# A change to a kernel

A Trainium2 kernel in raw Bass. Each change is traced through the code before it is run; then its result is given, and at the end why.

## The inputs

From the reference program:

~~~python
kernel_name = 'mk_perceiver_d1_seqx_r4_73dd31'
~~~

The reference program's inputs, by name, type and shape:

~~~text
x: float32 [1, 128, 512]
ctx_2048: float32 [1, 12544, 512]
mask_BxS2_ff1: float32 [1, 12544]
L0_xattn_Wq: float32 [512, 512]
L0_xattn_bq: float32 [512]
L0_xattn_Wk: float32 [512, 512]
L0_xattn_bk: float32 [512]
L0_xattn_Wv: float32 [512, 512]
L0_xattn_bv: float32 [512]
L0_xattn_Wqf: float32 [64, 32]
L0_xattn_Wkf: float32 [64, 32]
L0_xattn_Wo: float32 [512, 512]
L0_xattn_bo: float32 [512]
L0_attn_w_qkv: float32 [1536, 512]
L0_attn_w_swiglu: float32 [4096, 512]
L0_attn_w_out: float32 [512, 2048]
L0_ffn_w_router: float32 [2, 512]
L0_ffn_w_fc: float32 [2, 2048, 512]
L0_ffn_w_proj: float32 [2, 512, 2048]
~~~

## The kernel

This version passes the check below. Parts that the changes do not touch are left out, as marked.

~~~python
import concourse.bass as bass
from concourse import mybir
from contextlib import ExitStack
P = 128
D = 512
KC = D // P
NH = 16
HD = D // NH
FD = 64
NF = NH * FD
S_CTX = 12544
HALF = 256
CHUNK = 2 * HALF
TILES = CHUNK // P
NH_CTX = S_CTX // HALF
LAST = NH_CTX // 2
LAST_TILES = NH_CTX % 2 * (HALF // P)
NT = S_CTX // P
GRP = P // HD
GF = GRP * FD
NPAIR = NF // P
PAIR = 2 * HD
JOBS = 4
DFF = 2048
LN_EPS = 1e-5
RMS_EPS = 1.1920929e-07
DEN_EPS = 1e-8
CUM_EPS = 1e-6
GK, GQ, GV = 0, 1, 2
GG, GU, GD = (3, 5, 7, 10), (4, 6, 9, 11), (8, 12, 13, 14)
GF_, GP = (15, 16, 17, 19, 21, 23, 25, 27), (18, 20, 22, 24, 26, 28, 29, 30)
NG = 31
NG_EARLY = 4
SLOTS_EARLY = 7
RAWS, HIS = 11, 8
EARLY = SLOTS_EARLY * KC * D
PIECE = 1024
NPIECE = NG_EARLY * KC * D // PIECE
STAGE = EARLY - 8 * PIECE
BEFORE = [GK, GQ, GV]
SPLIT = [GG[0], GU[0], GG[1], GU[1], GG[2], GD[0], GU[2], GG[3], GU[3], GD[1], GD[2], *GF_[0:6], GP[3],
         GF_[6], GP[4], GF_[7], *GP[5:8]]
FIRST = 3
PIECES = [(g, h) for g in SPLIT for h in range(2)]
DOWNS = [0, 1, 2, *range(DFF // D + FIRST, 3 * DFF // D)]
def slot_of(g):
    return (g + 3) % RAWS
def perceiver_kernel(nc, x_in, ctx_in, mask_in, wq_in, bq_in, wk_in, bk_in, wv_in, bv_in, bdq_in, bdk_in,
                     bo_in, wo_in, wr_in, stream_in, ident_in, tri_in, out):
    f32, f32r = mybir.dt.float32, mybir.dt.float32r
    ALU, ACT, AX = mybir.AluOpType, mybir.ActivationFunctionType, mybir.AxisListType
    ctx = ExitStack()
    with ctx:
        def sb(name, shape, dt=f32, where=ctx):
            return where.enter_context(nc.sbuf_tensor(name, shape, dt))
        def sem(name):
            return ctx.enter_context(nc.semaphore(name))
# ... lines 58 to 80 left out
        ctx_raw = sb("ctx_raw", [P, KC, HALF], f32, phase)
        ctx_hi = sb("ctx_hi", [P, 2, KC, CHUNK], f32r, phase)
        ctx_lo = sb("ctx_lo", [P, 2, KC, CHUNK], f32r, phase)
        wv_hi = sb("wv_hi", [P, KC, D], f32r, phase)
        wv_lo = sb("wv_lo", [P, KC, D], f32r, phase)
        bd = sb("bd", [P, 2, P], f32r, phase)
        keys_2 = sb("keys_2", [P, 2, NPAIR, CHUNK], f32r, phase)
        fb = sb("fb", [P, 2, 2, P], f32, phase)
        kf = sb("kf", [P, 2, NPAIR, P], f32, phase)
# ... lines 90 to 116 left out
        def raw_slot(i):
            scope = ExitStack()
            raw_x.append(sb(f"raw{i}", [P, KC, D], f32, scope))
            scope.close()
            w_lo.append(sb(f"w_lo{i}", [P, KC, D], f32r))
# ... lines 122 to 129 left out
        def raw(g):
            r = slot_of(g)
            if r < SLOTS_EARLY:
                return early[:, r * KC * D:(r + 1) * KC * D].rearrange("p (k n) -> p k n", k=KC)
            return raw_x[r - SLOTS_EARLY][:, :, :]
        def low(g):
            return w_lo[slot_of(g)]
        def high(g):
            return w_lo[g] if g in BEFORE else w_hi[SPLIT.index(g) % HIS]
        wexp = kv_parts[:, 0:2, :, :].rearrange("p j x f -> p (j x f)")
        wval = kv_parts[:, 2:4, :, :].rearrange("p j x f -> p (j x f)")
        rcum = kv_parts[:, 4:6, :, :].rearrange("p j x f -> p (j x f)")
        def staged(at, n):
            return early[:, STAGE + at:STAGE + at + n]
# ... lines 144 to 152 left out
        def bank(name):
            return ctx.enter_context(nc.psum_tensor(name, [P, 512], f32))
# ... lines 155 to 157 left out
        kv_ps = ctx.enter_context(nc.psum_tensor("kv_ps", [P, NPAIR, 2, P], f32))
# ... lines 159 to 177 left out
        ctx_loaded = sem("ctx_loaded")
# ... lines 179 to 202 left out
        ctx_hi_ready = sem("ctx_hi_ready")
# ... lines 204 to 266 left out
        def wait_loaded(eng, g):
            r = slot_of(g)
            if g < NG_EARLY:
                eng.wait_ge(early_loaded, 16 * NPIECE)
            else:
                eng.wait_ge(slot_loaded[r], 16 * ((g + 3) // RAWS + (r >= SLOTS_EARLY)))
        def low_half(eng, g, h):
            eng.wait_ge(w_hi_ready, 2 * SPLIT.index(g) + h + 1)
            ks = slice(2 * h, 2 * h + 2)
            return eng.tensor_tensor(low(g)[:, ks, :], raw(g)[:, ks, :], high(g)[:, ks, :].bitcast(f32),
                                     ALU.subtract)
        block = ctx.enter_context(nc.Block())
        @block.sync
        def _(sp):
            def load_wk(i):
                sp.dma_start(wk_raw[:, wk_parts[i], :, :], wk_in[:, wk_parts[i], :, :]).then_inc(wk_loaded[i], 16)
# ... lines 283 to 293 left out
            def load_half(h):
                sp.wait_ge(ctx_lo_ready, 2 * h - 4)
                sp.dma_start(ctx_raw[:, :, :], ctx_in[h, :, :, :]).then_inc(ctx_loaded, 16)
# ... lines 297 to 314 left out
            def load_group(g):
                sp.dma_start(raw(g).rearrange("p (h k) n -> p h (k n)", h=2),
                             stream_in[2 * g:2 * g + 2, :, :].rearrange("h p f -> p h f")).then_inc(slot_loaded[slot_of(g)], 16)
# ... lines 318 to 326 left out
            for g in range(8, NG):
                sp.wait_ge(group_used, min(g - 7, 3) if g < 14 else g - 10)
                load_group(g)
            for b in range(2):
# ... lines 331 to 335 left out
        def _(pool):
# ... lines 337 to 339 left out
            def rstd(n, col, m):
                pool.wait_ge(var_ready, n)
                pool.tensor_tensor(stat[:, col:col + m], stat[:, col:col + m],
                                   half[:, 0:1].to_broadcast([P, m]), ALU.pow).then_inc(rstd_ready, 1)
            def split_ctx_low(g, s, t, raw=ctx_raw):
                pool.wait_ge(ctx_hi_ready, g - TILES + 1)
                cols = slice(t * P, (t + 1) * P)
                pool.tensor_tensor(ctx_lo[:, s, :, cols], raw[:, :, t % 2 * P:(t % 2 + 1) * P],
                                   ctx_hi[:, s, :, cols].bitcast(f32), ALU.subtract).then_inc(ctx_lo_ready, 1)
            def add_features(n, t, first=False):
                pool.wait_ge(kf_ready, n + 1)
                pool.wait_ge(consts_set, 3) if first else pool.wait_ge(ksum_added, n)
                pool.tensor_tensor(ksum_acc[:, :].rearrange("p (j f) -> p j f", f=P),
                                   ksum_acc[:, :].rearrange("p (j f) -> p j f", f=P), kf[:, t % 2, :, :], ALU.add)\
                    .then_inc(ksum_added, 1)
            def period(c, s, splits=TILES):
                n = TILES * c
                for t in range(TILES):
                    if t < splits:
                        split_ctx_low(n + 2 * TILES + t, s, t)
                    add_features(n + t, t)
# ... lines 361 to 367 left out
            for t in range(TILES):
                split_ctx_low(2 * TILES + t, 0, t)
                add_features(t, t, first=t == 0)
            with pool.Fori(1, LAST - 3, 2) as c:
                period(c, 1)
                period(c + 1, 0)
            period(LAST - 3, 1)
            period(LAST - 2, 0, splits=LAST_TILES)
            period(LAST - 1, 1, splits=0)
            pool.wait_ge(k_done, KC * (LAST + 1))
            pool.memset(kv_k[:, :, :], 0.0).then_inc(kv_zero, 1)
            pool.memset(ksum_k[:, :, :], 0.0).then_inc(kv_zero, 1)
            add_features(NT - 2, 0)
            pool.wait_ge(tail_small_loaded, 16 * 4)
            pool.wait_ge(den_left, 1)
            pool.tensor_tensor(att[:, :].rearrange("p (h e) -> p h e", h=NH),
                               bv[:, :].rearrange("p (h e) -> p h e", h=NH),
                               den[:, :].unsqueeze(2).to_broadcast([P, NH, HD]), ALU.mult).then_inc(bv_den_ready, 1)
            rstd(2, 8, 2)
            for i in range(2):
                pool.wait_ge(squares_ready, i + 1)
                pool.tensor_tensor(stat[:, 10 + i:11 + i], stat[:, 10 + i:11 + i], rms_eps[:, :], ALU.add)\
                    .then_inc(square_eps, 1)
                pool.wait_ge(square_eps, i + 1)
                pool.tensor_tensor(stat[:, 10 + i:11 + i], stat[:, 10 + i:11 + i], half[:, 0:1], ALU.pow)\
                    .then_inc(rms_ready, 1)
            z1 = gate[:, 0, :]
            pool.wait_ge(act_ready, 4)
            pool.tensor_scalar(z1, x1[:, :], stat[:, 6:7], stat[:, 8:9], ALU.subtract, ALU.mult).then_inc(z1_ready, 1)
            pool.wait_ge(z1_ready, 1)
            pool.tensor_tensor(x1[:, :], x1[:, :], z1, ALU.add).then_inc(x1_ready, 1)
            rstd(3, 8, 1)
        @block.scalar
        def _(act):
            act.wait_ge(consts_set, 1)
            act.activation(stat[:, 31:32], half[:, :], ACT.Copy)
            act.dma_start(bias_cols[:, 0:KC], bq_in).then_inc(bias_loaded, 16)
            act.dma_start(bias_cols[:, KC:2 * KC], bk_in).then_inc(bias_loaded, 16)
            act.dma_start(bdk, bdk_in).then_inc(bdk_loaded, 16)
            act.dma_start(bdq, bdq_in).then_inc(wq_loaded, 16)
            act.dma_start(mask[:, :], mask_in).then_inc(mask_loaded, 16)
            def split_ctx_high(h, s, t):
                act.wait_ge(ctx_loaded, 16 * (h - 2))
                split_tile_high(s, t)
            def split_tile_high(s, t, raw=ctx_raw):
                act.activation(ctx_hi[:, s, :, t * P:(t + 1) * P], raw[:, :, t % 2 * P:(t % 2 + 1) * P], ACT.Copy)\
                   .then_inc(ctx_hi_ready, 1)
            def keys_high(c, s, m, src, n):
                act.wait_ge(k_done, KC * c + m + 1)
                for h in range(2):
                    rows = slice(PAIR * h, PAIR * (h + 1))
                    act.activation(keys_2[rows, s, 2 * m + h, 0:n], src[rows, 0:n], ACT.Identity,
                                   bias=bias_cols[rows, KC + m:KC + m + 1]).then_inc(k_hi_ready, 1)
            def values_high(n, t, first, bank=v_bank):
                act.wait_ge(v_done, n + 1)
                if not first:
                    act.wait_ge(kv_done, n - 1)
                act.activation(v_2[:, t % 2, :, 0, :], bank[:, :].rearrange("p (j e) -> p j e", e=PAIR),
                               ACT.Copy).then_inc(v_hi_ready, 1)
            def features_share(n, i, first):
                job = JOBS * n + i
                act.wait_ge(f_done, job + 1)
                if not (first and i < 2):
                    act.wait_ge(fsum_ready, job - 1)
                act.activation(fb[:, i % 2, :, :], f_ps[i % 2][:, :].rearrange("p (j x f) -> p j x f", j=2, x=2)
                               [:, :, 1, :], ACT.Copy).then_inc(fb_ready, 1)
            def features_high(n, t):
                act.wait_ge(kf_ready, n + 1)
                act.activation(kf_2[:, t % 2, :, 0, :], kf[:, t % 2, :, :], ACT.Copy).then_inc(kf_hi_ready, 1)
            def features_high_half(t, b):
                act.wait_ge(kf_ready, NT - 1 if t == 0 else NT + b)
                js = slice(b * NPAIR // 2, (b + 1) * NPAIR // 2)
                act.activation(kf_2[:, t, js, 0, :], kf[:, t, js, :], ACT.Copy).then_inc(kf_hi_ready, 1)
            def tile(n, t, first=False, keys=(), splits=()):
                features_share(n, 0, first and t == 0)
                if not (first and t == 0):
                    features_high(n - 1, t - 1)
                features_share(n, 1, first and t == 0)
                values_high(n, t, first)
                for x in splits:
                    split_ctx_high(*x)
                features_share(n, 2, False)
                features_share(n, 3, False)
                for k in keys:
                    keys_high(*k)
            def tile_before_last(n, t):
                features_share(n, 0, False)
                features_high(n - 1, 1)
                for i in (1, 2):
                    features_share(n, i, False)
                values_high(n, t, False)
                features_share(n, 3, False)
            def tile_last(n, t):
                features_share(n, 0, False)
                features_high_half(0, 0)
                features_share(n, 1, False)
                features_high_half(0, 1)
                for i in (2, 3):
                    features_share(n, i, False)
                values_high(n, t, False, k_bank)
                for b in range(2):
                    features_high_half(1, b)
            def qkv_high(i):
                g, k = BEFORE[i // KC], i % KC
                act.activation(high(g)[:, k, :], raw(g)[:, k, :], ACT.Copy).then_inc(qkv_hi_ready, 1)
            def period(c, s, splits=TILES, keys=CHUNK, pieces=0):
                n = TILES * c
                for t in range(TILES):
                    tile(n + t, t, keys=((c + 1, 1 - s, t, k_bank, keys),),
                         splits=((2 * c + 4 + t // 2, s, t),) if t < splits else ())
                    if pieces:
                        qkv_high(TILES * (pieces - 1) + t)
            def split_wk_high(i):
                act.wait_ge(wk_loaded[i], 16)
                act.activation(wk_hi[:, wk_parts[i], :, :], wk_raw[:, wk_parts[i], :, :], ACT.Copy).then_inc(wk_hi_ready, 1)
            def split_ctx0_high(i):
                raw, ks, at = ctx0_parts[i]
                act.activation(ctx_hi[:, 0, ks, at:at + HALF], raw[:, ks, :], ACT.Copy).then_inc(ctx0_hi_ready, 1)
            split_wk_high(0)
            for i in range(2):
                act.wait_ge(ctxa_loaded[i], 16)
                split_ctx0_high(i)
            split_wk_high(1)
            split_wk_high(2)
            act.wait_ge(ctxb_loaded, 16)
            split_ctx0_high(2)
            split_ctx0_high(3)
            act.wait_ge(bdk_loaded, 16)
            act.activation(bd[:, 0, :], bdk, ACT.Copy).then_inc(bd_hi_ready, 1)
            act.wait_ge(bias_loaded, 32)
            for m in range(KC):
                keys_high(0, 0, m, k_first[m], CHUNK)
                if m == 0:
                    act.wait_ge(wv_loaded, 16)
                    act.activation(wv_hi[:, :, :], wv_raw, ACT.Copy).then_inc(wv_hi_ready, 1)
                if m == 1:
                    act.wait_ge(ctx_loaded, 16)
                    for t in (0, 1):
                        split_tile_high(1, t)
            act.wait_ge(ctx3_loaded, 16)
            for t in (2, 3):
                split_tile_high(1, t, ctx_raw_b)
            for t in range(TILES):
                tile(t, t, first=t < 2, keys=((1, 1, t, k_bank, CHUNK),), splits=((4 + t // 2, 0, t),))
            with act.Fori(1, LAST - 5, 2) as c:
                period(c, 1)
                period(c + 1, 0)
            act.wait_ge(early_loaded, 16 * NPIECE)
            period(LAST - 5, 1, pieces=1)
            period(LAST - 4, 0, pieces=2)
            period(LAST - 3, 1, pieces=3)
            period(LAST - 2, 0, splits=LAST_TILES)
            period(LAST - 1, 1, splits=0, keys=HALF)
            def weight_high(g):
                wait_loaded(act, g)
                if SPLIT.index(g) >= HIS:
                    act.wait_ge(group_used, SPLIT[SPLIT.index(g) - HIS] + 1)
                for h in range(2):
                    weight_half(g, h)
            def weight_half(g, h):
                ks = slice(2 * h, 2 * h + 2)
                act.activation(high(g)[:, ks, :], raw(g)[:, ks, :], ACT.Copy).then_inc(w_hi_ready, 1)
# ... lines 530 to 554 left out
            def turned_high(n):
                for b in range(2):
                    act.wait_ge(actT_done, 2 * n - 1 + b)
                    act.activation(act_hi[:, 2 * b:2 * b + 2, :], turn_ps[b][:, 0:2 * P].rearrange("p (k t) -> p k t", k=2),
                                   ACT.Copy).then_inc(act_hi_ready, 1)
            turned_high(2)
            act.wait_ge(tail_small_loaded, 16 * 4)
            act.activation(wr_2[:, :, 0:2], w_router[:, :, :], ACT.Copy).then_inc(wr_hi_ready, 1)
            act.wait_ge(group_used, GK + 1)
            act.activation(eq[:, :], k_ps[1], ACT.Square, scale=D ** -0.5, accum_out=stat[:, 10:11])\
               .then_inc(squares_ready, 1)
            act.wait_ge(rms_ready, 1)
            for cols in halves:
                act.activation(wexp[:, cols], k_ps[1][:, cols], ACT.Exp, scale=stat[:, 10:11]).then_inc(expk_ready, 1)
            act.wait_ge(group_used, GQ + 1)
            act.wait_ge(squares_ready, 1)
            act.activation(eq[:, :], k_ps[0], ACT.Square, scale=D ** -0.5, accum_out=stat[:, 11:12])\
               .then_inc(squares_ready, 1)
            act.activation(stat[:, 30:31], half[:, :], ACT.Sigmoid)
            act.wait_ge(squares_ready, 2)
            act.wait_ge(rms_ready, 2)
            act.activation(eq[:, :], k_ps[0], ACT.Sigmoid, scale=stat[:, 11:12]).then_inc(gateq_ready, 1)
            weight_high(GG[2])
            turned_high(3)
            weight_high(GD[0])
            def hidden_turned(n):
                act.wait_ge(hidT_done, n + 1)
                t = hid_hi[n % 2][:, :, :] if n in DOWNS else hid_T2[n % 2]
                act.activation(t, f_ps[n % 2][:, :].rearrange("p (k t) -> p k t", k=KC), ACT.Copy)\
                   .then_inc(hidT_ready, 1)
            nd = DFF // D
            for n in range(nd):
                act.wait_ge(group_used, GG[n] + 1)
                if n >= 2:
                    act.wait_ge(hid_ready, n - 1)
                if n == 0:
                    act.wait_ge(x1_ready, 1)
                act.activation(gate[:, n % 2, :], k_ps[n % 2], ACT.Sigmoid).then_inc(gateg_ready, 1)
                for g in ((GU[2], GG[3]), (), GD[2:3], GF_[1:2])[n]:
                    weight_high(g)
                if n:
                    hidden_turned(n - 1)
                for g in ((), (GU[3], GD[1]), GF_[0:1], ())[n]:
                    weight_high(g)
            hidden_turned(nd - 1)
            for g in GF_[2:4]:
                weight_high(g)
            turned_high(4)
            def expert_high(n):
                act.wait_ge(group_used, GF_[n] + 1)
                if n >= 2:
                    act.wait_ge(hid_ready, nd + n - 1)
                act.activation(gate[:, n % 2, :], k_ps[n % 2], ACT.Copy, scale=0.5)\
                   .then_inc(fc_half_ready, 1)
            act.wait_ge(logit_neg_ready, 1)
            act.activation(logit[:, 3:5], logit[:, 0:2], ACT.Exp, bias=logit[:, 2:3]).then_inc(expl_ready, 1)
            for n in range(2 * nd):
                expert_high(n)
                if n:
                    hidden_turned(nd + n - 1)
                for g in (GF_[4:5], GF_[5:6], GP[3:4], (GF_[6], GP[4]), GF_[7:8], GP[5:7], GP[7:8], ())[n]:
                    weight_high(g)
            hidden_turned(3 * nd - 1)
        @block.tensor
        def _(pe):
            def three(out_ps, st_hi, st_lo, mv_hi, mv_lo, start, stop, **kw):
                pe.matmul(out_ps, st_lo, mv_hi, start=start, stop=False, **kw)
                pe.matmul(out_ps, st_hi, mv_lo, start=False, stop=False, **kw)
                return pe.matmul(out_ps, st_hi, mv_hi, start=False, stop=stop, **kw)
            def keys_0(m, b, first=False):
                cols = slice(b * HALF, (b + 1) * HALF)
                for k in range(KC):
                    if first and k % 2 == 0:
                        pe.wait_ge(ctx0_lo_ready, 2 * b + k // 2 + 1)
                    last = three(k_first[m][:, cols], wk_hi[:, m, k, :], wk_lo[:, m, k, :], ctx_hi[:, 0, k, cols],
                                 ctx_lo[:, 0, k, cols], k == 0, k == KC - 1)
                if b == 1:
                    last.then_inc(k_done, 1)
            def keys(c, s, m, jobs, n=CHUNK):
                pe.wait_ge(ctx_lo_ready, TILES * (c - 1) + n // P)
                pe.wait_ge(k_lo_ready, 2 * (KC * c + m))
                for k in range(KC):
                    last = three(k_bank[:, 0:n], wk_hi[:, m, k, :], wk_lo[:, m, k, :],
                                 ctx_hi[:, s, k, 0:n], ctx_lo[:, s, k, 0:n], k == 0, k == KC - 1)
                    if k == KC - 1:
                        last.then_inc(k_done, 1)
                    if k % 2 == 0:
                        feature_job(*jobs[k // 2])
            def value_step(n, s, t, k, bank=v_bank):
                last = three(bank[:, :], ctx_hi[:, s, k, t * P:(t + 1) * P], ctx_lo[:, s, k, t * P:(t + 1) * P],
                             wv_hi[:, k, :], wv_lo[:, k, :], k == 0, k == KC - 1)
                if k == KC - 1:
                    last.then_inc(v_done, 1)
            def values(n, s, t, jobs):
                pe.wait_ge(v_lo_ready, n)
                for k in range(KC):
                    value_step(n, s, t, k)
                    if k % 2 == 0:
                        feature_job(*jobs[k // 2])
            def values_last(n, s, t, jobs):
                pe.wait_ge(v_lo_ready, n - t)
                if t == 1:
                    pe.wait_ge(k_lo_ready, 2 * KC * (LAST + 1))
                for k in range(KC):
                    value_step(n, s, t, k, k_bank if t else v_bank)
                    feature_job(*jobs[k])
            def values_0(jobs):
                pe.wait_ge(wv_lo_ready, 2)
                pe.wait_ge(k_lo_ready, 4)
                value_step(0, 0, 0, 0)
                feature_job(*jobs[0])
                value_step(0, 0, 0, 1)
                value_step(0, 0, 0, 2)
                pe.wait_ge(q_ready, 1)
                for j in range(NPAIR):
                    last = pe.matmul(kv_bank[j // 4][:, (j % 4) * P:(j % 4 + 1) * P], bdq[:, (j % 2) * P:(j % 2 + 1) * P],
                                     q_T[:, j // 2, :], start=True, stop=True)
                    if j % 4 == 3:
                        last.then_inc(qf_done, 1)
                feature_job(*jobs[1])
                value_step(0, 0, 0, 3)
            def feature_job(c, s, n, t, i, first=False):
                if t == 0:
                    pe.wait_ge(k_lo_ready, 2 * (KC * c + i + 1))
                if not (first and t == 0 and i < 2):
                    pe.wait_ge(fsum_ready, JOBS * n + i - 1)
                for j in (2 * i, 2 * i + 1):
                    last = pe.matmul(f_ps[i % 2][:, (j % 2) * 2 * P:(j % 2 + 1) * 2 * P],
                                     keys_2[:, s, j, t * P:(t + 1) * P], bd[:, :, :].rearrange("p x f -> p (x f)"),
                                     start=True, stop=True)
                last.then_inc(f_done, 1)
            def key_values(n, t, first=False):
                pe.wait_ge(v_lo_ready, n + 1)
                pe.wait_ge(kf_lo_ready, n + 1)
                for j in range(NPAIR):
                    last = key_value(j, t, first and j % 2 == 0, False)
                last.then_inc(kv_done, 1)
            def key_value(j, t, start, stop):
                return pe.matmul(kv_ps[:, j, :, :].rearrange("p x f -> p (x f)"),
                                 v_2[:, t % 2, j, :, :].rearrange("p x e -> p (x e)"),
                                 kf_2[:, t % 2, j, :, :].rearrange("p x f -> p (x f)"),
                                 start=start, stop=stop, skip_group_check=True)
            def feature_sums(part, b):
                for j in range(b * NPAIR // 2, (b + 1) * NPAIR // 2):
                    last = pe.matmul(v_bank[:, j * PAIR:(j + 1) * PAIR],
                                     kf[:, 1, j, :] if part else ksum_acc[:, j * P:(j + 1) * P], ones[:, :],
                                     start=part == 0 and j == 0, stop=part == 1, skip_group_check=True)
                return last
            def period_0():
                for t in range(TILES):
                    jobs = [(0, 0, t, t, i, True) for i in range(JOBS)]
                    if t == 0:
                        values_0(jobs)
                    else:
                        values(t, 0, t, jobs[0:2])
                    keys(1, 1, t, jobs[2:4])
                    if t == 1:
                        pe.wait_ge(qf_ready, 2)
                        pe.wait_ge(k_lo_ready, 2 * KC)
                    if t > 0:
                        key_values(t - 1, t + 1, first=t == 1)
            def period(c, s, n_keys=CHUNK):
                n = TILES * c
                for t in range(TILES):
                    jobs = [(c, s, n + t, t, i) for i in range(JOBS)]
                    values(n + t, s, t, jobs[0:2])
                    keys(c + 1, 1 - s, t, jobs[2:4], n_keys)
                    key_values(n + t - 1, t + 1)
            def period_last(c, s):
                n = TILES * c
                for t in range(LAST_TILES):
                    values_last(n + t, s, t, [(c, s, n + t, t, i) for i in range(JOBS)])
                    if t == 0:
                        key_values(n - 1, 1)
                pe.wait_ge(v_lo_ready, NT - 1)
                for b in range(2):
                    pe.wait_ge(kf_lo_ready, NT - 1 + b)
                    for j in range(b * NPAIR // 2, (b + 1) * NPAIR // 2):
                        last = key_value(j, 0, False, False)
                last.then_inc(kv_done, 1)
                pe.wait_ge(ksum_added, NT - 1)
                for b in range(2):
                    feature_sums(0, b)
                for b in range(2):
                    pe.wait_ge(kf_ready, NT + b)
                    last = feature_sums(1, b)
                last.then_inc(ksumT_done, 1)
                pe.wait_ge(v_lo_ready, NT)
                for b in range(2):
                    pe.wait_ge(kf_lo_ready, NT + 1 + b)
                    for j in range(b * NPAIR // 2, (b + 1) * NPAIR // 2):
                        last = key_value(j, 1, False, True)
                    last.then_inc(kv_done, 1)
            def keep_warm(n, by=None, of=None):
                for _ in range(n):
                    pe.matmul(k_bank[:, :], ident[:, :] if by is None else by, x_sb[:, :] if of is None else of,
                              start=True, stop=True)
            def transposes(ps, src):
                for k in range(KC):
                    last = pe.transpose(ps[:, k * P:(k + 1) * P], src[:, k * P:(k + 1) * P], ident[:, :])
                return last
            def out_half(b):
                for k in range(KC):
                    if k % 2 == 0:
                        pe.wait_ge(actT_ready, 1 + k // 2)
                    last = pe.matmul(o_ps[b], act_T[:, k, :], w_o[:, k, b * D // 2:(b + 1) * D // 2], start=k == 0,
                                     stop=k == KC - 1)
                last.then_inc(o_done, 1)
            def wait_low(g, h):
                if g in BEFORE:
                    pe.wait_ge(qkv_lo_ready, KC * BEFORE.index(g) + 2 * h + 2)
                else:
                    pe.wait_ge(w_lo_ready, PIECES.index((g, h)) + 1)
            def wait_high(g):
                if g in BEFORE:
                    pe.wait_ge(qkv_hi_ready, KC * BEFORE.index(g) + KC)
                else:
                    pe.wait_ge(w_hi_ready, 2 * SPLIT.index(g) + 2)
            def hi_hi(g, ps, x, cols, start, turned=0):
                wait_high(g)
                for k in range(KC):
                    if turned and k % 2 == 0:
                        pe.wait_ge(act_hi_ready, 2 * (turned - 2) + 1 + k // 2)
                    pe.matmul(ps, x[:, k, :], high(g)[:, k, cols], start=start and k == 0, stop=False)
            def hi_lo(g, ps, x, cols):
                for k in range(KC):
                    if k % 2 == 0:
                        wait_low(g, k // 2)
                    pe.matmul(ps, x[:, k, :], low(g)[:, k, cols], start=False, stop=False)
            def lo_hi(g, ps, x, cols, stop, turned=0):
                for k in range(KC):
                    if turned and k % 2 == 0:
                        pe.wait_ge(actT_ready, 2 * turned - 1 + k // 2)
                    last = pe.matmul(ps, x[:, k, :], high(g)[:, k, cols], start=False, stop=stop and k == KC - 1)
                return last
            full = slice(0, D)
            def group(g, ps, turned=0):
                hi_hi(g, ps, act_hi, full, True, turned)
                hi_lo(g, ps, act_hi, full)
                lo_hi(g, ps, act_lo, full, True, turned).then_inc(group_used, 1)
# ... lines 795 to 822 left out
            def denominators(js):
                for j in js:
                    last = pe.matmul(den_ps[:, j * PAIR:(j + 1) * PAIR], qf_T[:, j, :], ksum_k[:, j, :], start=True,
                                     stop=True)
                return last
# ... lines 828 to 845 left out
            def turn(n, src, ps):
                for b in range(2):
                    pe.wait_ge(act_ready, 2 * n - 1 + b)
                    for k in (0, 1):
                        last = pe.transpose(ps[b][:, k * P:(k + 1) * P], src[:, (2 * b + k) * P:(2 * b + k + 1) * P],
                                            ident[:, :])
                    last.then_inc(actT_done, 1)
# ... lines 853 to 860 left out
            def key_sum(b):
                pe.wait_ge(expk_ready, b + 1)
                pe.matmul(key_sum_ps[b], tri[:, :], wexp[:, halves[b]], start=True, stop=True).then_inc(cum_done, 1)
# ... lines 864 to 872 left out
            for b in range(2):
# ... lines 874 to 876 left out
                last = lo_hi(GV, val_ps[b], act_lo, cols, True)
                last.then_inc(value_done if b == 0 else group_used, 1)
            for b in range(2):
                pe.wait_ge(wval_ready, b + 1)
# ... lines 881 to 886 left out
            def hidden_turn(n):
                pe.wait_ge(hid_ready, n + 1)
                if n >= 2:
                    pe.wait_ge(hidT_ready, n - 1)
                if n - 2 in DOWNS:
                    pe.wait_ge(hidT_lo_ready, DOWNS.index(n - 2) + 1)
                transposes(f_ps[n % 2], hid[:, n % 2, :]).then_inc(hidT_done, 1)
            def hidden_down(n, g, first, last_one):
                w = raw(g)
                wait_loaded(pe, g)
                pe.wait_ge(hidT_ready, n + 1)
                for b, k in ([(b, k) for b in range(2) for k in range(KC)] if last_one else
                             [(b, k) for k in range(KC) for b in range(2)]):
                    last = pe.matmul(half_ps[b], hid_T2[n % 2][:, k, :], w[:, k, b * D // 2:(b + 1) * D // 2],
                                     start=first and k == 0, stop=last_one and k == KC - 1)
                    if last_one and (b, k) == (0, KC - 1):
                        last.then_inc(half_done, 1)
                last.then_inc(group_used, 1)
            def hidden_down_split(n, g, first, last_one):
                i = DOWNS.index(n)
                pe.wait_ge(hidT_ready, n + 1)
                wait_high(g)
                for bs in ([[0], [1]] if last_one else [[0, 1]]):
                    for x, w, low_w in ((hid_hi, high(g), False), (hid_hi, low(g), True), (hid_lo, high(g), False)):
                        if x is hid_lo:
                            pe.wait_ge(hidT_lo_ready, i + 1)
                        for k in range(KC):
                            if low_w and k % 2 == 0:
                                wait_low(g, k // 2)
                            for b in bs:
                                last = pe.matmul(half_ps[b], x[n % 2][:, k, :], w[:, k, b * D // 2:(b + 1) * D // 2],
                                                 start=first and x is hid_hi and not low_w and k == 0,
                                                 stop=last_one and x is hid_lo and k == KC - 1)
                    if bs == [0]:
                        last.then_inc(half_done, 1)
                last.then_inc(group_used, 1)
            nd = DFF // D
            for n in range(nd + 1):
                if n < nd:
                    if n >= 2:
                        pe.wait_ge(hid_ready, n - 1)
                    group(GG[n], k_ps[n % 2], 0 if n else 3)
                    if n == 2:
                        hidden_down_split(0, GD[0], True, False)
# ... lines 931 to 938 left out
            for n in range(2 * nd + 2):
# ... lines 940 to 945 left out
                        last = pe.matmul(v_ps[0][:, 0:4], act_hi[:, k, :], wr_2[:, k, :], start=False, stop=k == KC - 1)
                    last.then_inc(logit_done, 1)
                    hi_lo(GF_[0], k_ps[0], act_hi, full)
                    lo_hi(GF_[0], k_ps[0], act_lo, full, True).then_inc(group_used, 1)
                elif n < 2 * nd:
                    if n >= 2:
                        pe.wait_ge(hid_ready, nd + n - 1)
                    group(GF_[n], k_ps[n % 2])
                if 1 <= n <= 2 * nd:
                    hidden_turn(nd + n - 1)
                if n >= 2:
                    if n - 2 < FIRST:
                        hidden_down(nd + n - 2, GP[n - 2], n == 2, False)
                    else:
                        hidden_down_split(nd + n - 2, GP[n - 2], False, n == 2 * nd + 1)
        @block.vector
        def _(dve):
            links = [0]
            def link(ins):
                links[0] += 1
                ins.then_inc(chain, 1)
                dve.wait_ge(chain, links[0])
            def moments_of(src):
                link(dve.bn_stats(stat[:, 0:6], src))
                link(dve.bn_aggr(stat[:, 6:8], stat[:, 0:6]))
                dve.tensor_scalar(stat[:, 8:9], stat[:, 7:8], LN_EPS, None, ALU.add).then_inc(var_ready, 1)
            def normed(n, dst, src, ready):
                dve.wait_ge(rstd_ready, n)
                for cols in halves:
                    dve.tensor_scalar(dst[:, cols], src[:, cols], stat[:, 6:7], stat[:, 8:9],
                                      ALU.subtract, ALU.mult).then_inc(ready, 1)
            def keys_low(c, s, m, src, n):
                for h in range(2):
                    dve.wait_ge(k_hi_ready, 2 * (KC * c + m) + h + 1)
                    rows, other = slice(PAIR * h, PAIR * (h + 1)), slice(PAIR * (1 - h), PAIR * (2 - h))
                    dve.scalar_tensor_tensor(
                        out=keys_2[other, s, 2 * m + h, 0:n], in0=src[rows, 0:n],
                        scalar=bias_cols[rows, KC + m:KC + m + 1],
                        in1=keys_2[rows, s, 2 * m + h, 0:n].bitcast(f32), op0=ALU.add, op1=ALU.subtract)\
                       .then_inc(k_lo_ready, 1)
            def values_low(n, t, bank=v_bank):
                dve.wait_ge(v_hi_ready, n + 1)
                dve.tensor_tensor(v_2[:, t % 2, :, 1, :], bank[:, :].rearrange("p (j e) -> p j e", e=PAIR),
                                  v_2[:, t % 2, :, 0, :].bitcast(f32), ALU.subtract).then_inc(v_lo_ready, 1)
            def features_sum(n, t, i, first):
                if i == 0 and not first:
                    dve.wait_ge(ksum_added, n - 1)
                    dve.wait_ge(kf_lo_ready, n - 1)
                dve.wait_ge(fb_ready, JOBS * n + i + 1)
                dve.tensor_tensor(kf[:, t % 2, 2 * i:2 * i + 2, :],
                                  f_ps[i % 2][:, :].rearrange("p (j x f) -> p j x f", j=2, x=2)[:, :, 0, :],
                                  fb[:, i % 2, :, :], ALU.add).then_inc(fsum_ready, 1)
            def masked_features(n, t):
                dve.wait_ge(fsum_ready, JOBS * n + JOBS)
                dve.tensor_scalar(kf[:, t % 2, :, :], kf[:, t % 2, :, :], 0.0, mask[:, bass.ds(n, 1)], ALU.max,
                                  ALU.mult)\
                   .then_inc(kf_ready, 1)
            def features_low(n, t):
                dve.wait_ge(kf_hi_ready, n + 1)
                dve.tensor_tensor(kf_2[:, t % 2, :, 1, :], kf[:, t % 2, :, :], kf_2[:, t % 2, :, 0, :].bitcast(f32),
                                  ALU.subtract)\
                   .then_inc(kf_lo_ready, 1)
            def features_low_half(t, b):
                js = slice(b * NPAIR // 2, (b + 1) * NPAIR // 2)
                dve.wait_ge(kf_hi_ready, NT - 1 + 2 * t + b)
                dve.tensor_tensor(kf_2[:, t, js, 1, :], kf[:, t, js, :], kf_2[:, t, js, 0, :].bitcast(f32),
                                  ALU.subtract).then_inc(kf_lo_ready, 1)
            def masked_features_last(b):
                js = slice(b * NPAIR // 2, (b + 1) * NPAIR // 2)
                dve.wait_ge(fsum_ready, JOBS * (NT - 1) + 2 * b + 2)
                dve.tensor_scalar(kf[:, 1, js, :], kf[:, 1, js, :], 0.0, mask[:, NT - 1:NT], ALU.max, ALU.mult)\
                   .then_inc(kf_ready, 1)
            def tile(n, t, first=False, keys=()):
                features_sum(n, t, 0, first)
                if not (first and t == 0):
                    features_low(n - 1, t - 1)
                features_sum(n, t, 1, False)
                if first and t == 0:
                    queries_out()
                values_low(n, t)
                for i in range(2, JOBS):
                    features_sum(n, t, i, False)
                masked_features(n, t)
                for k in keys:
                    keys_low(*k)
            def low_pieces(a, b):
                for g, h in PIECES[a:b]:
                    low_half(dve, g, h).then_inc(w_lo_ready, 1)
            def tile_before_last(n, t):
                features_sum(n, t, 0, False)
                features_low(n - 1, 1)
                for i in (1, 2):
                    features_sum(n, t, i, False)
                values_low(n, t)
                features_sum(n, t, 3, False)
                masked_features(n, t)
            def tile_last(n, t):
                features_sum(n, t, 0, False)
                features_low_half(0, 0)
                features_sum(n, t, 1, False)
                features_low_half(0, 1)
                masked_features_last(0)
                for i in (2, 3):
                    features_sum(n, t, i, False)
                masked_features_last(1)
                features_low_half(1, 0)
                values_low(n, t, k_bank)
                features_low_half(1, 1)
            def qkv_low(i):
                g, k = BEFORE[i // KC], i % KC
                dve.wait_ge(qkv_hi_ready, i + 1)
                dve.tensor_tensor(low(g)[:, k, :], raw(g)[:, k, :], high(g)[:, k, :].bitcast(f32), ALU.subtract)\
                   .then_inc(qkv_lo_ready, 1)
            def period(c, s, keys=CHUNK, pieces=0):
                n = TILES * c
                for t in range(TILES):
                    i = TILES * (pieces - 1) + t
                    if pieces and i:
                        qkv_low(i - 1)
                    tile(n + t, t, keys=((c + 1, 1 - s, t, k_bank, keys),))
            def queries_out():
                for b in range(2):
                    dve.wait_ge(qf_done, b + 1)
                    dve.tensor_scalar(qf_T[:, 4 * b:4 * b + 4, :], kv_bank[b].rearrange("p (k t) -> p k t", k=4),
                                      0.0, None, ALU.max).then_inc(qf_ready, 1)
            def wk_low(i):
                dve.wait_ge(wk_hi_ready, i + 1)
                dve.tensor_tensor(wk_lo[:, wk_parts[i], :, :], wk_raw[:, wk_parts[i], :, :],
                                  wk_hi[:, wk_parts[i], :, :].bitcast(f32), ALU.subtract).then_inc(wk_lo_ready, 1)
            def ctx0_low(i):
                raw, ks, at = ctx0_parts[i]
                dve.wait_ge(ctx0_hi_ready, i + 1)
                dve.tensor_tensor(ctx_lo[:, 0, ks, at:at + HALF], raw[:, ks, :],
                                  ctx_hi[:, 0, ks, at:at + HALF].bitcast(f32), ALU.subtract).then_inc(ctx0_lo_ready, 1)
            wk_low(0)
            ctx0_low(0)
            ctx0_low(1)
            wk_low(1)
            wk_low(2)
            dve.wait_ge(x_loaded, 16)
            moments_of(x_sb[:, :])
            ctx0_low(2)
            ctx0_low(3)
            normed(1, z0, x_sb[:, :], z0_ready)
            dve.wait_ge(bd_hi_ready, 1)
            dve.tensor_tensor(bd[:, 1, :], bdk, bd[:, 0, :].bitcast(f32), ALU.subtract)\
               .then_inc(bd_lo_ready, 1)
            dve.wait_ge(bias_loaded, 32)
            keys_low(0, 0, 0, k_first[0], CHUNK)
            dve.wait_ge(z0T_done, 1)
            dve.tensor_copy(z0_T, f_ps[0][:, :].rearrange("p (k t) -> p k t", k=KC)).then_inc(z0T_ready, 1)
            dve.wait_ge(wv_hi_ready, 1)
            dve.tensor_tensor(wv_lo[:, 0:KC // 2, :], wv_raw[:, 0:KC // 2, :],
                              wv_hi[:, 0:KC // 2, :].bitcast(f32), ALU.subtract).then_inc(wv_lo_ready, 1)
            for m in (1, 2):
                keys_low(0, 0, m, k_first[m], CHUNK)
            dve.wait_ge(q_done, 1)
            for m in range(KC):
                last = dve.tensor_scalar(q_T[:, m, :], f_ps[1][:, m * P:(m + 1) * P], bias_cols[:, m:m + 1],
                                         None, ALU.add)
            last.then_inc(q_ready, 1)
            keys_low(0, 0, 3, k_first[3], CHUNK)
            dve.wait_ge(mask_loaded, 16)
            for t in range(TILES):
                tile(t, t, first=t < 2, keys=((1, 1, t, k_bank, CHUNK),))
            with dve.Fori(1, LAST - 5, 2) as c:
                period(c, 1)
# ... lines 1113 to 1117 left out
            period(LAST - 2, 0)
            period(LAST - 1, 1, keys=HALF)
            tile_before_last(NT - 2, 0)
            tile_last(NT - 1, 1)
# ... lines 1122 to 1138 left out
            def by_head(a):
                return a.rearrange("p (h e) -> p h e", h=NH)
            def per_head(a):
                return a.unsqueeze(2).to_broadcast([P, NH, HD])
# ... lines 1143 to 1149 left out
            def turned(n):
                for b in range(2):
                    ks, src = slice(2 * b, 2 * b + 2), turn_ps[b][:, 0:2 * P].rearrange("p (k t) -> p k t", k=2)
                    if n == 1:
                        dve.wait_ge(actT_done, b + 1)
                        dve.tensor_copy(act_T[:, ks, :], src).then_inc(actT_ready, 1)
                    else:
                        dve.wait_ge(act_hi_ready, 2 * (n - 2) + b + 1)
                        dve.tensor_tensor(act_lo[:, ks, :], src, act_hi[:, ks, :].bitcast(f32), ALU.subtract)\
                           .then_inc(actT_ready, 1)
            turned(1)
            link(dve.tensor_tensor(x1[:, :], x_sb[:, :], bo[:, :], ALU.add))
            def centered(ps, wait):
                for b, cols in enumerate(halves):
                    wait(b)
                    link(dve.tensor_tensor(x1[:, cols], x1[:, cols], ps[b], ALU.add))
                    link(dve.bn_stats(moments[:, b, :], x1[:, cols]))
                link(dve.bn_aggr(stat[:, 6:8], moments[:, :, :].rearrange("p b s -> p (b s)")))
                for cols in halves:
                    dve.tensor_scalar(att[:, cols], x1[:, cols], stat[:, 6:7], None, ALU.subtract).then_inc(act_ready, 1)
# ... lines 1170 to 1184 left out
            def value_product(b, sem_, count):
                cols = halves[b]
                dve.wait_ge(sem_, count)
                dve.scalar_tensor_tensor(out=wval[:, cols], in0=val_ps[b], scalar=stat[:, 9:10], in1=wexp[:, cols],
                                         op0=ALU.mult, op1=ALU.mult).then_inc(wval_ready, 1)
            def gated(b):
                link(dve.tensor_tensor(rcum[:, halves[b]], rcum[:, halves[b]], eq[:, halves[b]], ALU.mult))
            def attended(b):
                dve.wait_ge(cum_done, 3 + b)
                dve.tensor_tensor(att[:, halves[b]], sum_ps[b], rcum[:, halves[b]], ALU.mult).then_inc(act_ready, 1)
# ... lines 1195 to 1205 left out
            def hidden_low(n):
                dve.wait_ge(hidT_ready, n + 1)
                dve.tensor_tensor(hid_lo[n % 2][:, :, :], f_ps[n % 2][:, :].rearrange("p (k t) -> p k t", k=KC),
                                  hid_hi[n % 2][:, :, :].bitcast(f32), ALU.subtract).then_inc(hidT_lo_ready, 1)
# ... lines 1210 to 1224 left out
            def half_wait(g):
                def wait(b):
                    if b == 0:
                        dve.wait_ge(half_done, 1 if g == GD[-1] else 2)
                    else:
                        dve.wait_ge(group_used, g + 1)
                return wait
# ... lines 1232 to 1264 left out
def kernel(**inputs):
# ... lines 1266 to 1269 left out
    def by_in(w):
        n_out, n_in = w.shape
        return w.T.reshape(n_in // P, P, n_out).transpose(1, 0, 2)
    def blocks(w, heads):
        b = np.zeros((HD * heads, FD * heads), w.dtype)
        for h in range(heads):
            b[HD * h:HD * (h + 1), FD * h:FD * (h + 1)] = w.T
        return b
# ... lines 1278 to 1288 left out
    arrays = {
# ... lines 1290 to 1299 left out
        "bdk": np.tile(blocks(a["L0_xattn_Wkf"], 2), (2, 1)),
# ... lines 1301 to 1309 left out
    args = [nc.dram_tensor(k, v.shape, mybir.dt.from_np(v.dtype), kind="ExternalInput").ap()
            for k, v in arrays.items()]
    args.append(nc.dram_tensor("out_0", (1, P, D), mybir.dt.float32, kind="ExternalOutput").ap())
# ... lines 1313 to 1316 left out
~~~

## The check

Each version is built for the chip and then run in the instruction-level simulator with its race detector on. The run must end, and the outputs must be finite and agree with the reference within bounds. A version can fail by a data race, a semaphore race, a deadlock, NaN or inf, wrong values, a read of memory that it has not written, or a refusal by the build. The simulator fills memory that was never written with NaN and refuses most reads of bytes that still belong to an earlier tile.

## Change 1, to the kernel above

~~~diff
--- before.py
+++ after.py
@@ -439,13 +439,16 @@
                 js = slice(b * NPAIR // 2, (b + 1) * NPAIR // 2)
                 act.activation(kf_2[:, t, js, 0, :], kf[:, t, js, :], ACT.Copy).then_inc(kf_hi_ready, 1)
             def tile(n, t, first=False, keys=(), splits=()):
-                features_share(n, 0, first and t == 0)
+                for i in range(2):
+                    features_share(n, i, first and t == 0)
                 if not (first and t == 0):
                     features_high(n - 1, t - 1)
-                features_share(n, 1, first and t == 0)
-                values_high(n, t, first)
+                if first:
+                    values_high(n, t, first)
                 for x in splits:
                     split_ctx_high(*x)
+                if not first:
+                    values_high(n, t, first)
                 features_share(n, 2, False)
                 features_share(n, 3, False)
                 for k in keys:
@@ -630,7 +633,7 @@
                                  ctx_lo[:, 0, k, cols], k == 0, k == KC - 1)
                 if b == 1:
                     last.then_inc(k_done, 1)
-            def keys(c, s, m, jobs, n=CHUNK):
+            def keys(c, s, m, jobs, n=CHUNK, apart=False):
                 pe.wait_ge(ctx_lo_ready, TILES * (c - 1) + n // P)
                 pe.wait_ge(k_lo_ready, 2 * (KC * c + m))
                 for k in range(KC):
@@ -638,19 +641,23 @@
                                  ctx_hi[:, s, k, 0:n], ctx_lo[:, s, k, 0:n], k == 0, k == KC - 1)
                     if k == KC - 1:
                         last.then_inc(k_done, 1)
-                    if k % 2 == 0:
-                        feature_job(*jobs[k // 2])
+                    if apart:
+                        if k % 2 == 0:
+                            feature_job(*jobs[k // 2])
+                    elif k == 0:
+                        for job in jobs:
+                            feature_job(*job)
             def value_step(n, s, t, k, bank=v_bank):
                 last = three(bank[:, :], ctx_hi[:, s, k, t * P:(t + 1) * P], ctx_lo[:, s, k, t * P:(t + 1) * P],
                              wv_hi[:, k, :], wv_lo[:, k, :], k == 0, k == KC - 1)
                 if k == KC - 1:
                     last.then_inc(v_done, 1)
             def values(n, s, t, jobs):
+                for job in jobs:
+                    feature_job(*job)
                 pe.wait_ge(v_lo_ready, n)
                 for k in range(KC):
                     value_step(n, s, t, k)
-                    if k % 2 == 0:
-                        feature_job(*jobs[k // 2])
             def values_last(n, s, t, jobs):
                 pe.wait_ge(v_lo_ready, n - t)
                 if t == 1:
@@ -707,7 +714,7 @@
                         values_0(jobs)
                     else:
                         values(t, 0, t, jobs[0:2])
-                    keys(1, 1, t, jobs[2:4])
+                    keys(1, 1, t, jobs[2:4], apart=t == 0)
                     if t == 1:
                         pe.wait_ge(qf_ready, 2)
                         pe.wait_ge(k_lo_ready, 2 * KC)
@@ -1017,11 +1024,11 @@
                    .then_inc(kf_ready, 1)
             def tile(n, t, first=False, keys=()):
                 features_sum(n, t, 0, first)
-                if not (first and t == 0):
-                    features_low(n - 1, t - 1)
                 features_sum(n, t, 1, False)
                 if first and t == 0:
                     queries_out()
+                else:
+                    features_low(n - 1, t - 1)
                 values_low(n, t)
                 for i in range(2, JOBS):
                     features_sum(n, t, i, False)
~~~

### Trace

1. The hunks in order.
 - ACT `tile`: shares 0 and 1 (`f_ps`, `fb`) now come before `features_high(n-1)` (`kf_2`). When `first` is false, `split_ctx_high` (`ctx_hi`) now precedes `values_high` (`v_2`, `v_done`, `kv_done`).
 - PE `keys`: new `apart` flag. With it false, jobs 2 and 3 both follow k=0.
 - PE `values`: jobs 0 and 1 come before the `v_lo_ready` wait and the four value steps.
 - PE `period_0`: `apart=t == 0`.
 - DVE `tile`: `features_sum` 1 precedes `features_low(n-1)`, which takes the else branch of `queries_out`.

2. Tile 0 of period 0.
 - ACT: share 0, share 1, no `features_high`, then `values_high` because `first` is true, then the split. This equals the earlier sequence.
 - DVE: sums 0 and 1, `queries_out`, `values_low`, also the earlier sequence.
 - PE: `values_0` is untouched, and `apart=True` keeps the job after k=0 and the job after k=2. Nothing changes for tile 0.

3. Does the PE job order still respect the two `f_ps` banks?
 - `feature_job` waits `fsum_ready >= 4n+i-1`. For tile 6 the waits are 23, 24, 25 and 26.
 - Job 0 overwrites `f_ps[0]`, last used by job 2 of tile 5, whose sum is number 23. Job 1 needs sum 24. Job 2 needs sum 25, which is job 0 of tile 6.
 - Each wait names exactly the last reader of its bank. DVE follows ACT's copy through `fb_ready`, so ACT's read is covered too. The banks close.

4. Could the new order deadlock? Take middle tile n=6 (c=1, t=2).
 - PE jobs 0 and 1 need sums 23 and 24, both from DVE's tile 5.
 - ACT shares 0 and 1 need `f_done` 25 and 26, both posted before the value steps. DVE sums 0 and 1 follow.
 - `features_low(5)` needs `kf_hi_ready >= 6`, which ACT posts after share 1.
 - PE's values wait `v_lo_ready >= 6`, from tile 5. `keys(2, 0, 2, ...)` waits `k_lo_ready >= 20`, reached at the end of DVE's tile 5.
 - Jobs 2 and 3 need sums 25 and 26, supplied before DVE blocks on `values_low`. `key_values(5, ...)` needs `v_lo_ready` 6 and `kf_lo_ready` 6, both available.
 - `values_high(6)` needs `kv_done >= 5`, which `key_values(4)` posts at the end of PE's tile 5.
 - At t=0, job 3 of period c waits `k_lo_ready >= 2*(4c+4)`, reached at the end of the preceding period. No cycle appears.

5. Is `kf_2` still free when `features_high(n-1)` writes it?
 - Slot (n-1)%2 was last read by `key_values(n-3)`, whose completion makes `kv_done` n-2.
 - `values_high(n-1)`, in ACT's preceding tile, executes `act.wait_ge(kv_done, n - 2)` in effect, and it stays ahead of `features_high(n-1)`. For tile 3, that is tile 2's wait for 1.
 - The low half follows through `kf_hi_ready`. This closes.

6. Is `kf` safe when `features_sum(n, t, 1)` runs before `features_low(n-1)`?
 - Sum 1 writes `kf[:, t % 2, 2:4, :]`, while `features_low(n-1)` reads the other slot.
 - Sum 0 waits `ksum_added >= n-1` and `kf_lo_ready >= n-1`, so Pool and DVE are done with tile n-2. ACT's read precedes that low half. Closed.

7. Who reads the bytes that the moved `split_ctx_high` writes?
 - The period's call gives `splits=((2 * c + 4 + t // 2, s, t),)`. It writes `ctx_hi[:, s, :, t * P:(t + 1) * P]`.
 - PE's `value_step(n, s, t, k)` reads the same `ctx_hi[:, s, k, t * P:(t + 1) * P]` as stationary operand, for the same c, s and t.
 - The split therefore puts the context of period c+2 over exactly the columns that the value product of this tile uses.
 - Before the change, `values_high` ran first and its `act.wait_ge(v_done, n + 1)` ordered the overwrite after the last value step.

8. Does another wait replace that one? Take the earliest case, n=2 in period 0 (t=2, `first` false, split (5, 0, 2)).
 - ACT passes `f_done >= 9` and `f_done >= 10`, with `fsum_ready` 7 and 8. PE posts `f_done` 9 and 10 from jobs 0 and 1, now issued ahead of all four value steps, so they say nothing of those steps.
 - `features_high(1, 1)` waits `kf_ready >= 2`, DVE's tile 1.
 - `split_ctx_high` itself waits only `ctx_loaded >= 48`. SP's load of half 5 waits `ctx_lo_ready >= 6`, which follows Pool's low splits of half 4 (tiles 0 and 1 of this period). That chain reaches at most the value steps of tiles 0 and 1.
 - None of these depends on `v_done >= 3`. ACT may write columns 256:384 of `ctx_hi[:, 0]` while PE reads them for tile 2.

9. Does the hazard recur, and does it spread?
 - At n=6 the split (7, 1, 2) writes `ctx_hi[:, 1, :, 256:384]` with only `f_done` 26 behind it, while `value_step(6, 1, 2, k)` reads those columns. Every Fori trip repeats this, up to the last full set of splits in period LAST-3, and in LAST-2 for t=0 and 1 (`LAST_TILES` is 2).
 - Pool's `split_ctx_low` waits `ctx_hi_ready` and writes `ctx_lo[:, s, :, cols]`, read by the same value steps. It inherited its order through ACT's `v_done` wait, so it loses that order too.
 - Different engines synchronize only through semaphores, as the Trainium skill's architecture page states, so queue position on ACT does not order a PE read.

10. The remaining places.
 - `v_2` keeps both waits inside `values_high`.
 - `k_bank` is still released by `k_lo_ready`, and `v_bank` by `v_lo_ready >= n` before the value steps.
 - The tail routines `tile_before_last`, `tile_last` and `values_last` are unedited. No new operand, shape or allocation appears.

11. Weighing. Slots, banks and progress close. The overwrite of `ctx_hi`, and after it `ctx_lo`, has no ordering against the current tile's value matmuls from tile 2 of period 0 onward. The missing order holds on every schedule, while altered values depend on timing. The forecast is that the race detector reports ACT's split against PE's read first.

Verdict before the run: it fails with a data race (chance of passing: 4 in 100).

### Result

The version failed with a data race.

~~~text
RaceCondition: Single-core race (core 0)
WRITE(ctx_hi) without proper synchronization with prior op READ(ctx_hi) which is PE instruction #206, but this WRITE is only synchronized with PE instructions through #203.
Prior Instruction I-1754 :  PE Matmult out=[dt.float32@v_bank_set:[[512, 128], [1, 512]]] in=[dt.float32r@wv_hi_set:[[2048, 128], [1, 512]], dt.float32r@ctx_hi_set+256:[[4096, 128], [1, 128]]] start_tensor_calc=False stop_tensor_calc=False tile_size=(128, 128) tile_position=(0, 0) 
Current Instruction I-471 : ACT Activation wait:S[ctx_loaded]>=48 out=[dt.float32r@ctx_hi_set+256:[[4096, 128], [512, 4], [1, 128]]] in=[dt.float32@ctx_raw_set:[[1024, 128], [256, 4], [1, 128]], 0, 1, 0] func=ActivationFunctionType.Copy  update:S[ctx_hi_ready]++1
~~~

## Trying a fix

Steps 7 and 8 found it: PE matmul 206 reads `ctx_hi` at offset 256, and the ACT write carrying `ctx_loaded` >= 48 is tile 2's split, ordered only through 203. It needs `v_done` >= n + 1; waiting at the split keeps it ahead of `values_high`.

~~~diff
--- before.py
+++ after.py
@@ -447,4 +447,5 @@
                     values_high(n, t, first)
                 for x in splits:
+                    act.wait_ge(v_done, n + 1)
                     split_ctx_high(*x)
                 if not first:
~~~

The wait puts every split after its tile's four value steps, and Pool's `ctx_lo` write inherits that through `ctx_hi_ready`. The value steps need only `v_lo_ready` >= n from the preceding tile, so no cycle forms; the half being loaded depends on splits of earlier tiles. Job order, banks, `kf_2` and `kf` were recounted and close. The left-out lines are the remaining risk, and a small one. Chance of passing: 92 in 100.

The patched version passed the check.

The run confirms that the wait removes the reported race and exposes no second one; the patched version was not run on a chip. It cures the fault: the split is tied to its own tile's value steps and, from tile 2 on, still precedes `values_high`. It gives up the split's overlap with those steps. For tiles 0 and 1 of period 0 the added wait repeats the one `values_high` has already made. The value steps need more than `v_lo_ready`: in `values`, which serves from tile 1 until the tail's `values_last`, they also stand behind jobs 0 and 1 on PE's queue, whose waits on `fsum_ready` and, at t=0, on `k_lo_ready` are met by earlier tiles, so there is still no cycle.

## Why change 1 failed

Engines run in parallel, and only semaphores order them, as the code and the Trainium skill's architecture page show. Before the change, the wait inside `values_high` protected the context columns. Moving PE's jobs ahead of the value steps only widened the gap: job 1 used to follow the k=2 step. A chip is exposed too: ACT may replace context columns before PE has used them, depending on timing.

The trace in hindsight. Steps 7 and 8 decided it: they found the moved `split_ctx_high` and showed that no other wait stands in for the one on `v_done`. The result settles that race. The follow-on `ctx_lo` race in step 9 is not named by the message; it holds by the code, and the patched version closes it through `ctx_hi_ready`. The deadlock check in step 4 is supported by the patched version passing with the change's other moves retained.

To carry over. When an overwrite is moved ahead of another operation on its queue, list the waits inside that operation and check whether one of them released the overwritten buffer. If the other engine's work is reordered too, recount what the remaining semaphore values actually cover.
